# A change to a kernel

A Trainium2 kernel in raw Bass. Each change is traced through the code before it is run; then its result is given, and at the end why.

## The inputs

From the reference program:

~~~python
kernel_name = 'mk_hybrid_d1_jaxref_r4_aa5c6a'
~~~

The reference program's inputs, by name, type and shape:

~~~text
L0_attn_a_x: float32 [4, 1024, 256]
L0_attn_a_M_init: float32 [256, 256]
L0_attn_a_eta_w: float32 [256]
L0_attn_a_eta_b: float32 [1]
L0_attn_a_alpha_w: float32 [256]
L0_attn_a_alpha_b: float32 [1]
L0_attn_a_gate_w: float32 [256]
L0_attn_a_gate_b: float32 [1]
L0_attn_a_vg_w1: float32 [256, 256]
L0_attn_a_vg_w2: float32 [256, 256]
L0_attn_b_Wqkv: float32 [768, 256]
L0_attn_b_bqkv: float32 [768]
L0_attn_b_Wo: float32 [256, 256]
L0_attn_b_bo: float32 [256]
L0_ffn_gate_w: float32 [8, 256]
L0_ffn_w_gate: float32 [8, 256, 352]
L0_ffn_w_up: float32 [8, 256, 352]
L0_ffn_w_down: float32 [8, 352, 256]
L0_ffn_sw_gate: float32 [256, 352]
L0_ffn_sw_up: float32 [256, 352]
L0_ffn_sw_down: float32 [352, 256]
L0_ffn_shared_gate_w: float32 [1, 256]
~~~

## The kernel

This version passes the check below. Parts that the changes do not touch are left out, as marked.

~~~python
import concourse.bass as bass
from concourse import mybir
from contextlib import ExitStack
F32 = mybir.dt.float32
I32 = mybir.dt.int32
U32 = mybir.dt.uint32
BF16 = mybir.dt.bfloat16
ALU = mybir.AluOpType
ACT = mybir.ActivationFunctionType
AX = mybir.AxisListType
P = 128
B, S, D = 4, 1024, 256
# ... lines 13 to 34 left out
def ffn_phase(nc, tag, X, stats, ident, ones, work, W, weights_loaded, xn_d, ys, store=None):
# ... lines 36 to 38 left out
    with ctx:
# ... lines 40 to 95 left out
        ps = [ctx.enter_context(nc.psum_tensor(f"{tag}_ps{i}", [P, 512], F32)) for i in range(8)]
# ... lines 97 to 210 left out
        def _(act):
# ... lines 212 to 238 left out
            def step(n, n0, u, k, i=0):
# ... lines 240 to 242 left out
                before = n0 + u - 1
                if NA <= before and (k == "routed" or before < LAST):
                    j = before - NA
# ... lines 246 to 257 left out
        def _(dve):
# ... lines 259 to 345 left out
            def one_hots(i):
                c = slice(i * PIECE, (i + 1) * PIECE)
# ... lines 348 to 445 left out
        def _(pe):
            def transpose_rows(bank, u):
                for k in range(KD):
                    last = nc.tensor.transpose(bank[:, k * P:(k + 1) * P], src[u][:, k * P:(k + 1) * P], ident[:, :])
# ... lines 450 to 491 left out
            def gate_up(n, u, e):
# ... lines 493 to 497 left out
                for half, (bank, done) in enumerate(((psG, g_done), (psU, u_done))):
                    for k in range(KD):
                        last = nc.tensor.matmul(bank[u][:, 0:I], srcT[u][:, k, :],
# ... lines 501 to 510 left out
            def down(n, u, e, before):
                pe.wait_ge(hidT_ready, n + 1)
                if before == "shared":
                    pe.wait_ge(d_used, n)
                elif before == "routed":
                    pe.wait_ge(y_ready, n - NA)
                elif before == "late":
# ... lines 518 to 562 left out
def memory_phase(nc, tag, X, x_loaded, stats, ident, ones, work, m0T, w1T, w2T, weights_loaded, rates_w, rates_b, gate_w, gate_b, later_loads):
# ... lines 564 to 566 left out
    with ctx:
# ... lines 568 to 604 left out
        ps = [ctx.enter_context(nc.psum_tensor(f"{tag}_ps{i}", [P, 512], F32)) for i in range(8)]
        psO = [ps[0:2], ps[2:4]]; psU = ps[4:6]; psE = ps[6]; psF = ps[7]
# ... lines 607 to 652 left out
        def _(act):
            nc.scalar.preload_act_table(ACT.Sqrt)
            def scales(b):
                tiles = slice(b * TB, (b + 1) * TB)
# ... lines 657 to 690 left out
            def step(tq, v, first=False):
# ... lines 692 to 695 left out
                for o in range(KD):
                    act.wait_ge(o_done, t * KD + (o + 1))
                    nc.scalar.copy(y[q][:, o, :, c, :], psO[c][o][:, 0:B * XC].rearrange("p (b x) -> p b x", b=B)[:, :, 0:CHUNK]
# ... lines 699 to 710 left out
        def _(dve):
# ... lines 712 to 714 left out
            def scales(b):
                tiles = slice(b * TB, (b + 1) * TB)
# ... lines 717 to 816 left out
            def step(tq, v, no_result, first=False):
# ... lines 818 to 821 left out
                for o in range(KD):
                    out = psO[v % 2][o][:, 0:B * XC].rearrange("p (b c) -> p b c", b=B)
# ... lines 824 to 895 left out
        def _(pe):
# ... lines 897 to 941 left out
            def first_memory(t, v, o):
                for k in range(KD):
                    nc.tensor.matmul(psO[v % 2][o][:, 0:B * XC], m0T[:, k, o * P:(o + 1) * P],
# ... lines 945 to 953 left out
                                     start=(k == 0), stop=False, skip_group_check=True)
            def result_outputs(tq, v, i):
                q = 0 if v >= 2 else 1
                b = v % 2 * 2 + i
                pe.wait_ge(y_scaled, tq * 4 + (2 if v >= 2 else 0))
                for o in range(KD):
                    last = nc.tensor.matmul(psF[:, o * P:(o + 1) * P], y[q][:, o, b, :, :].rearrange("p c s -> p (c s)"),
                                            ident[:, :], start=False, stop=(o == KD - 1), skip_group_check=True)
                last.then_inc(f_done, 1)
            def step(tq, v, no_result, first=False, last_step=False):
                t = tq * 4 + v
                q, c = v // 2, v % 2
                if not first:
                    pe.wait_ge(Erow_ready, t)
                for o in range(KD):
                    nc.tensor.matmul(psO[v % 2][o][:, 0:B * XC], Erow[:, o * P:(o + 1) * P],
                                     G[:, t, :, :].rearrange("p b c -> p (b c)"), start=False, stop=True).then_inc(o_done, 1)
                if not last_step:
                    if not first:
                        pe.wait_ge(ye_ready, t)
                    first_memory(t + 1, v + 1, 0)
                pe.wait_ge(y_copied, t * KD + KD)
                if not first:
                    pe.wait_ge(n2_ready, t)
                for j in range(KD):
                    for o in range(KD):
                        last = nc.tensor.matmul(psU[j][:, 0:B * CHUNK], w1T[:, o, j * P:(j + 1) * P],
                                                y[q][:, o, :, c, :], start=(o == 0), stop=(o == KD - 1))
                    last.then_inc(u_done, 1)
                if not last_step:
                    first_memory(t + 1, v + 1, 1)
                if not no_result:
                    result_hidden(tq, v, 0)
                    result_outputs(tq, v, 0)
                pe.wait_ge(hs_ready, t * KD + KD)
                for o in range(KD):
                    for j in range(KD):
                        last = nc.tensor.matmul(psE[:, o * B:(o + 1) * B], w2s[:, j, o * P:(o + 1) * P], hs[:, j, :],
                                                start=(j == 0), stop=(j == KD - 1))
                last.then_inc(e_done, 1)
                if not no_result:
                    result_hidden(tq, v, 1)
                pe.wait_ge(ET_ready, t + 1)
                for o in range(KD):
                    last = nc.tensor.matmul(psE[0:ROWS, D + o * P:D + (o + 1) * P], ET[:, o, :, :].rearrange("p t b -> p (t b)"),
                                            ident[:, :], start=True, stop=True)
                last.then_inc(ER_done, 1)
                pe.wait_ge(prods_ready, t + 1)
                nc.tensor.matmul(psU[1][:, 256:256 + 2 * B], ones[:, :], prods[:, :, :].rearrange("p q b -> p (q b)"),
                                 start=True, stop=True).then_inc(pq_done, 1)
                if not no_result:
                    result_outputs(tq, v, 1)
            for o in range(KD):
                first_memory(0, 0, o)
            for v in range(4):
                step(0, v, v < 2, v == 0)
            with pe.Fori(1, NC // 4 - 1) as tq:
                for v in range(4):
                    step(tq, v, False)
            for v in range(4):
                step(NC // 4 - 1, v, False, False, v == 3)
            for v in range(2):
                for i in range(2):
                    result_hidden(NC // 4, v, i)
                    result_outputs(NC // 4, v, i)
HEADS, HD = 16, 16
GROUP = 4
NG = HEADS // GROUP
CT = 4
CW = CT * P
NCH = TOKENS // CW
QT = S // P
HALF = 512
Q_PARTS = [0, 0, 0, 1, 1, 2]
K_PARTS = [0, 1, 2, 0, 1, 0]
KROWS = len(Q_PARTS) * HD
MROWS = KROWS + 3
VC = HD + 1
UNITS = QT * GROUP
SLOTS = 2 * QT
# ... lines 1034 to 1039 stand in the diff
        self.ks = [sb(f"ks{g}", [MROWS, GROUP, S], BF16) for g in range(NG)]
        self.va = [sb(f"va{g}", [P, QT, GROUP * VC]) for g in range(NG)]
        self.mx = [sb(f"mx{v}", [P, UNITS]) for v in range(2)]
        self.mxr = sb("mxr", [P, QT * GROUP])
        self.zeros = sb("zeros", [P, QT * GROUP])
        self.mx3 = sb("mx3", [P, QT, GROUP, 3], BF16)
        self.mxT = [sb(f"mxT{v}", [GROUP * 3, S], BF16) for v in range(2)]
        self.loaded = [sem(f"loaded{g}") for g in range(NG)]
        self.v_loaded = [sem(f"v_loaded{g}") for g in range(NG)]
        self.unit_done = sem("unit_done")
        self.unit_used = sem("unit_used")
        self.mx_ready = sem("mx_ready")
        self.mxT_done = sem("mxT_done")
        self.mxT_ready = sem("mxT_ready")
        self.mx_rows = [sem(f"mx_rows{g}") for g in range(NG)]
        self.rows_ready = sem("rows_ready")
def following(b, g):
    return (b, g + 1) if g + 1 < NG else (b + 1, 0)
def before(b, g, n):
    return b * (NG * n) + g * n
def load_group(sp, a, b, g, qk_d, v_d):
    for dst, w, parts in ((a.qs, 0, Q_PARTS), (a.ks, 1, K_PARTS)):
        for i, part in enumerate(parts):
            sp.dma_start(dst[g][i * HD:(i + 1) * HD, :, :],
                         qk_d[w, part, b, g * GROUP * HD:(g + 1) * GROUP * HD, :]
                         .rearrange("(r d) t -> d r t", d=HD)).then_inc(a.loaded[g], 16)
    sp.dma_start(a.va[g][:, :, :], v_d[b, g, :, :, :]).then_inc(a.v_loaded[g], 16)
def by_columns(nc, out, stationary, moving):
    for j in range(0, P, 32):
        last = nc.tensor.matmul(out[j:j + 32, :], stationary[:, j:j + 32], moving, start=True, stop=True,
                                tile_position=(0, j), skip_group_check=True)
    return last
def maximum_products(nc, a, bank, g, v):
    q, r = divmod(v, GROUP)
    for h in range(2):
        product = by_columns(nc, bank[:, h, :], a.qs[g][0:KROWS, r, q * P:(q + 1) * P],
                             a.ks[g][0:KROWS, r, h * HALF:(h + 1) * HALF])
    return product
def maximum_reduction(nc, a, bank, g, v):
    return nc.vector.tensor_reduce(a.mx[g % 2][:, v:v + 1], bank[:, :, :].rearrange("p h k -> p (h k)"), AX.X, ALU.max)
def maximum_parts(nc, pool, a, g, found):
    pool.wait_ge(*found)
    mx = a.mx[g % 2]
    part = lambda i: a.mx3[:, :, :, i].rearrange("p q r -> p (q r)")
    nc.gpsimd.tensor_tensor(part(0), mx[:, :], a.zeros[:, :], ALU.add)
    pool.drain()
    nc.gpsimd.tensor_tensor(a.mxr[:, :], mx[:, :], part(0), ALU.subtract)
    pool.drain()
    nc.gpsimd.tensor_copy(part(1), a.mxr[:, :])
    pool.drain()
    nc.gpsimd.tensor_tensor(part(2), a.mxr[:, :], part(1), ALU.subtract).then_inc(a.mx_ready, 1)
def maxima_rows(nc, pe, a, bank, identb, b, g, v, bank_free):
    pe.wait_ge(a.mx_ready, before(b, g, 1) + 1)
    if bank_free is not None:
        pe.wait_ge(*bank_free)
    for q in range(QT // 2):
        last = nc.tensor.matmul(bank[0:GROUP * 3, q * P:(q + 1) * P],
                                a.mx3[:, v * (QT // 2) + q, :, :].rearrange("p r c -> p (r c)"),
                                identb[:, :], start=True, stop=True)
    last.then_inc(a.mxT_done, 1)
def maxima_out(nc, act, a, bank, b, g, v):
    act.wait_ge(a.mxT_done, before(b, g, 2) + (v + 1))
    nc.scalar.copy(a.mxT[g % 2][:, v * HALF:(v + 1) * HALF], bank[0:GROUP * 3, :]).then_inc(a.mxT_ready, 1)
def place_rows(sp, a, b, g):
    sp.wait_ge(a.mxT_ready, before(b, g, 2) + 2)
    for r in range(GROUP):
        sp.dma_start(a.qs[g][KROWS:MROWS, r, :], a.mxT[g % 2][r * 3:(r + 1) * 3, :]).then_inc(a.mx_rows[g], 16)
def attention_phase(nc, tag, X, stats, ident, identb, wqk, wv, bqk, bv, bo, weights_loaded, qk_d, v_d, O):
    ctx = ExitStack()
    sems = []
    ctx.callback(release, nc, sems)
    with ctx:
        sb = lambda n, s, d=F32: ctx.enter_context(nc.sbuf_tensor(f"{tag}_{n}", s, d))
        sem = lambda n: new_semaphore(nc, sems, f"{tag}_{n}")
        a = HandedOn(sb, sem)
        qkv_phase(nc, f"{tag}_qkv", X, stats, ident, identb, wqk, wv, bqk, bv, bo, weights_loaded, a, qk_d, v_d)
        scores_phase(nc, f"{tag}_scores", ident, identb, a, qk_d, v_d, O)
def qkv_phase(nc, tag, X, stats, ident, identb, wqk, wv, bqk, bv, bo, weights_loaded, a, qk_d, v_d):
    ctx = ExitStack()
    sems = []
    ctx.callback(release, nc, sems)
    with ctx:
# ... lines 1122 to 1129 left out
        vt = [[sb(f"vt{u}{j}", [P, HEADS, VC]) for j in range(CT)] for u in range(2)]
        ps = [ctx.enter_context(nc.psum_tensor(f"{tag}_ps{i}", [P, 512], F32)) for i in range(6)]
        psT, psQ, psV = ps[0:2], ps[2:4], ps[4:6]
        psS = ctx.enter_context(nc.psum_tensor(f"{tag}_psS", [P, 2, HALF], F32))
# ... lines 1134 to 1148 left out
        def _(sp):
            for c in range(NCH):
# ... lines 1151 to 1156 left out
                for j in range(CT):
                    sp.wait_ge(v_ready, c * CT + j + 1)
                    sp.dma_start(v_d[b, :, :, half * CT + j, :].rearrange("g p c -> p g c"),
                                 vt[u][j][:, :, :].rearrange("p (g h) c -> p g (h c)", g=NG)).then_inc(v_stored[u], 16)
# ... lines 1161 to 1166 left out
                if 1 <= c < 1 + NG:
# ... lines 1168 to 1172 left out
        def _(pool):
            nc.gpsimd.memset(a.zeros[:, :], 0.0).then_inc(a.rows_ready, 1)
            pool.wait_ge(a.rows_ready, 1)
            for g in range(NG):
# ... lines 1177 to 1222 left out
        def _(dve):
            nc.vector.memset(eps[:, :], EPS)
            for u in range(2):
                for j in range(CT):
                    nc.vector.memset(vt[u][j][:, :, HD:VC], 1.0)
# ... lines 1228 to 1273 left out
                last.then_inc(T_done, 1)
            def maxima(c, i):
                for g, v in early_maxima(c, i):
                    if v == 0:
                        pe.wait_ge(a.loaded[g], 16 * 2 * len(Q_PARTS))
                    if (g, v) != (0, 0):
                        pe.wait_ge(a.unit_used, g * UNITS + v)
                    maximum_products(nc, a, psS, g, v).then_inc(a.unit_done, 1)
            rows_in(0)
            pe.wait_ge(*weights_loaded)
            for c in range(NCH):
                u = c % 2
                pe.wait_ge(xT_ready, c + 1)
                for m in range(NM):
                    if c * NM + m >= 2:
                        pe.wait_ge(rest_ready, c * NM + m - 1)
                    for k in range(KD):
                        last = nc.tensor.matmul(psQ[m % 2][:, :], wqk[:, k, m * P:(m + 1) * P], xT[u][:, k, :],
                                                start=(k == 0), stop=(k == KD - 1))
                    last.then_inc(qk_done, 1)
                    maxima(c, m)
                if c == NCH - 1:
                    for v in range(2):
                        maxima_rows(nc, pe, a, psT[v], identb, 0, 0, v, None)
                if c + 1 < NCH:
                    rows_in(c + 1)
                for j in range(CT):
                    if c * CT + j >= 2:
                        pe.wait_ge(v_ready, c * CT + j - 1)
                    for k in range(KD):
                        last = nc.tensor.matmul(psV[j % 2][:, 0:D], xT[u][:, k, j * P:(j + 1) * P], wv[:, k, :],
                                                start=(k == 0), stop=(k == KD - 1))
                    last.then_inc(v_done, 1)
                    maxima(c, NM + j)
def taken_along(b, g, s):
    nb, ng = following(b, g)
    first = (s + LEAD) % SLOTS * SHARE
    if s >= SLOTS - LEAD:
        nb, ng = following(nb, ng)
    return nb, ng, range(first, first + SHARE) if in_range(nb, ng) else ()
def in_range(b, g):
    return not (isinstance(b, int) and b >= B)
MAX_T = (SLOTS - LEAD, SLOTS - LEAD + 1)
SUMS_T = (2, QT + 2)
def units_before(b, g, s):
    uses = lambda g, s: len(taken_along(b, g, s)[2]) + (s in SUMS_T)
    here = sum(uses(gg, x) for gg in range(g) for x in range(SLOTS)) + sum(uses(g, x) for x in range(s))
    return b * (NG * (UNITS + len(SUMS_T))) + here, here % 2
def exps_of(b, g):
    uses = []
    for s in range(SLOTS):
        uses += [(s, r) for r in range(GROUP)]
        if s in MAX_T and in_range(*following(b, g)):
            uses.append(MAX_T.index(s))
    return uses
def scores_phase(nc, tag, ident, identb, a, qk_d, v_d, O):
    ctx = ExitStack()
    sems = []
    ctx.callback(release, nc, sems)
    with ctx:
        sb = lambda n, s, d=F32: ctx.enter_context(nc.sbuf_tensor(f"{tag}_{n}", s, d))
        sem = lambda n: new_semaphore(nc, sems, f"{tag}_{n}")
        qs, ks, va, loaded, v_loaded = a.qs, a.ks, a.va, a.loaded, a.v_loaded
        mxT_ready, mx_rows = a.mxT_ready, a.mx_rows
        pt = [sb(f"pt{v}", [P, GROUP, HALF]) for v in range(2)]
        osb = [sb(f"osb{h}", [P, HALF]) for h in range(2)]
        rden = [sb(f"rden{h}", [P, QT // 2, GROUP]) for h in range(2)]
        psS = [ctx.enter_context(nc.psum_tensor(f"{tag}_psS{h}", [P, 2, HALF], F32)) for h in range(2)]
        psE = [ctx.enter_context(nc.psum_tensor(f"{tag}_psE{h}", [P, HALF], F32)) for h in range(E_BANKS)]
        psO = ctx.enter_context(nc.psum_tensor(f"{tag}_psO", [P, HALF], F32))
        psO_cleared = sem("psO_cleared")
        s_done = sem("s_done"); s_used = sem("s_used")
        e_done = sem("e_done"); p_ready = sem("p_ready"); pv_done = sem("pv_done")
        o_ready = sem("o_ready")
        EARLY = 4
        exps_before = lambda b, g, s, r: before(b, g, SLOTS * GROUP) + (s * GROUP + r)
        block = ctx.enter_context(nc.Block())
        @block.sync
        def _(sp):
            def group(b, g, last):
# ... lines 1354 to 1360 stand in the diff
                    group(b, g, False)
            for g in range(NG):
                group(B - 1, g, True)
        @block.gpsimd
        def _(pool):
            def parts(b, g):
                maximum_parts(nc, pool, a, following(b, g)[1], (s_used, units_before(b, g, SLOTS - LEAD)[0]))
            with pool.Fori(0, B - 1) as b:
                for g in range(NG):
                    parts(b, g)
            for g in range(NG - 1):
                parts(B - 1, g)
        @block.scalar
        def _(act):
            nc.scalar.preload_act_table(ACT.Exp)
            def exps(b, g, s, r, first=False):
# ... lines 1377 to 1397 stand in the diff
                        maxima_out(nc, act, a, psE[exps_of(b, g).index(v) % E_BANKS], *following(b, g), v)
            slots(0, 0, range(EARLY), first=True)
            with act.Fori(0, B - 1) as b:
                for g in range(NG):
                    slots(b, g, range(EARLY, SLOTS))
                    slots(*following(b, g), range(EARLY))
            for g in range(NG):
                slots(B - 1, g, range(EARLY, SLOTS), last=g == NG - 1)
                if g + 1 < NG:
                    slots(B - 1, g + 1, range(EARLY))
            sums_out(B - 1, NG - 1, 1)
        @block.vector
        def _(dve):
            nc.vector.memset(psO[:, :], 0.0).then_inc(psO_cleared, 1)
            def divide(b, g, h, use, bank):
                dve.wait_ge(s_done, use + 1)
                view = psS[bank][:, 0, :].rearrange("p (t r c) -> p t r c", r=GROUP, c=32)
                nc.vector.reciprocal(rden[h][:, :, :], view[:, :, :, HD])
                dve.drain()
                tiles = bass.ds(b * QT + h * (QT // 2), QT // 2)
                nc.vector.tensor_tensor(O[:, tiles, g * GROUP * HD:(g + 1) * GROUP * HD]
                                        .rearrange("p t (r c) -> p t r c", c=HD), view[:, :, :, 0:HD],
                                        rden[h][:, :, :, None].to_broadcast([P, QT // 2, GROUP, HD]),
                                        ALU.mult).then_inc(s_used, 1)
            def slots(b, g, which, first=False):
                for s in which:
                    use, bank = units_before(b, g, s)
                    nb, ng, which_max = taken_along(b, g, s)
                    for v in which_max:
                        dve.wait_ge(s_done, use + 1)
                        maximum_reduction(nc, a, psS[bank], ng, v).then_inc(s_used, 1)
                        use, bank = use + 1, 1 - bank
                    if s == SUMS_T[0] and not first:
                        divide(*(b, g - 1) if g else (b - 1, NG - 1), 1, use, bank)
                    elif s == SUMS_T[0]:
                        dve.wait_ge(s_done, use + 1)
                        dve.drain().then_inc(s_used, 1)
                    if s == SUMS_T[1]:
                        divide(b, g, 0, use, bank)
            slots(0, 0, range(EARLY), first=True)
            with dve.Fori(0, B - 1) as b:
                for g in range(NG):
                    slots(b, g, range(EARLY, SLOTS))
                    slots(*following(b, g), range(EARLY))
            for g in range(NG):
                slots(B - 1, g, range(EARLY, SLOTS))
                if g + 1 < NG:
                    slots(B - 1, g + 1, range(EARLY))
            use, bank = units_before(B - 1, NG - 1, SLOTS)
            divide(B - 1, NG - 1, 1, use, bank)
        @block.tensor
        def _(pe):
            def bank_of_exps(b, g, use, first=False):
                uses = exps_of(b, g)
                if use < E_BANKS:
                    if not first:
                        pe.wait_ge(p_ready, before(b, g, SLOTS * GROUP) + (use - E_BANKS + 1))
                elif isinstance(uses[use - E_BANKS], tuple):
                    pe.wait_ge(p_ready, exps_before(b, g, *uses[use - E_BANKS]) + 1)
                else:
                    pe.wait_ge(mxT_ready, before(*following(b, g), 2) + (uses[use - E_BANKS] + 1))
                return psE[use % E_BANKS]
            def scores(b, g, s, r, first=False):
                half, kt = divmod(s, QT)
# ... lines 1462 to 1477 stand in the diff
                if not (first and use < 2):
                    pe.wait_ge(s_used, use - 1)
                maximum_products(nc, a, psS[bank], ng, v).then_inc(s_done, 1)
            def sums_T(b, g, h, use, bank):
                pe.wait_ge(o_ready, before(b, g, 2) + (h + 1))
                pe.wait_ge(s_used, use - 1)
                for q in range(QT // 2):
                    last = nc.tensor.transpose(psS[bank][:, 0, q * P:(q + 1) * P], osb[h][:, q * P:(q + 1) * P], ident[:, :])
                last.then_inc(s_done, 1)
            def slots(b, g, which, first=False, last=False):
                nb, ng = following(b, g)
                pb, pg = (b, g - 1) if g else (b - 1, NG - 1)
                for s in which:
                    use, bank = units_before(b, g, s)
                    mb, mg, units = taken_along(b, g, s)
                    if s == 0:
# ... lines 1494 to 1513 stand in the diff
                        pe.wait_ge(s_used, use - 1)
                        pe.drain().then_inc(s_done, 1)
                    if s == SUMS_T[1]:
                        sums_T(b, g, 0, use, bank)
                    if s in MAX_T and not last:
                        v = MAX_T.index(s)
                        maxima_rows(nc, pe, a, bank_of_exps(b, g, exps_of(b, g).index(v)), identb, nb, ng, v, None)
            pe.wait_ge(psO_cleared, 1)
            slots(0, 0, range(EARLY), first=True)
            with pe.Fori(0, B - 1) as b:
                for g in range(NG):
                    slots(b, g, range(EARLY, SLOTS))
                    slots(*following(b, g), range(EARLY))
            for g in range(NG):
# ... lines 1528 to 1534 stand in the diff
    ctx = ExitStack()
    sems = []
    ctx.callback(release, nc, sems)
    with ctx:
        sb = lambda n, s, d=F32: ctx.enter_context(nc.sbuf_tensor(f"{tag}_{n}", s, d))
        sem = lambda n: new_semaphore(nc, sems, f"{tag}_{n}")
        o = [sb(f"o{u}", [P, D]) for u in range(4)]
        oT = [sb(f"oT{u}", [P, KD, P]) for u in range(2)]
        psT = [ctx.enter_context(nc.psum_tensor(f"{tag}_psT{u}", [P, 512], F32)) for u in range(2)]
        psY = [ctx.enter_context(nc.psum_tensor(f"{tag}_psY{u}", [P, 512], F32)) for u in range(2)]
        o_copied = sem("o_copied"); T_done = sem("T_done"); oT_ready = sem("oT_ready"); y_done = sem("y_done"); y_used = sem("y_used")
        block = ctx.enter_context(nc.Block())
        @block.scalar
        def _(act):
            def rows_out(t, u):
                act.wait_ge(T_done, t + 1)
                nc.scalar.copy(oT[u % 2][:, :, :].rearrange("p k t -> p (k t)"), psT[u % 2][:, 0:D]).then_inc(oT_ready, 1)
            for u in range(4):
                nc.scalar.copy(o[u][:, :], O[:, u, :]).then_inc(o_copied, 1)
            with act.Fori(0, NT // 4 - 1) as tt:
                for u in range(4):
                    rows_out(tt * 4 + u, u)
                    nc.scalar.copy(o[u][:, :], O[:, tt * 4 + (u + 4), :]).then_inc(o_copied, 1)
            for u in range(4):
                rows_out(NT - 4 + u, u)
        @block.vector
        def _(dve):
            with dve.Fori(0, NT // 4) as tt:
                for u in range(4):
                    t = tt * 4 + u
                    dve.wait_ge(y_done, t + 1)
                    nc.vector.tensor_tensor(X[:, t, :], X[:, t, :], psY[u % 2][:, 0:D], ALU.add).then_inc(y_used, 1)
                    dve.wait_ge(y_used, t + 1)
                    nc.vector.bn_stats(stats[:, t, :], X[:, t, :])
        @block.tensor
        def _(pe):
            def transposes(t, u, first=False):
                pe.wait_ge(o_copied, t + 1)
                if not first:
                    pe.wait_ge(oT_ready, t - 1)
                for k in range(KD):
                    last = nc.tensor.transpose(psT[u % 2][:, k * P:(k + 1) * P], o[u][:, k * P:(k + 1) * P], ident[:, :])
                last.then_inc(T_done, 1)
            def product(t, u, first=False):
                pe.wait_ge(oT_ready, t + 1)
                if not first:
                    pe.wait_ge(y_used, t - 1)
                for k in range(KD):
                    last = nc.tensor.matmul(psY[u % 2][:, 0:D], oT[u % 2][:, k, :], wo[:, k, :],
                                            start=(k == 0), stop=(k == KD - 1))
                last.then_inc(y_done, 1)
            transposes(0, 0, True)
            pe.wait_ge(*weights_loaded)
            for t in range(3):
                transposes(t + 1, t + 1, t == 0)
                product(t, t, t < 2)
            with pe.Fori(0, NT // 4 - 1) as tt:
                for u in range(4):
                    t = tt * 4 + (3 + u)
                    transposes(t + 1, u)
                    product(t, (3 + u) % 4)
            product(NT - 1, 3)
def memory_moe_attention_moe_kernel(nc, x, m0T, w1T, w2T, rates_w, rates_b, gate_w, gate_b,
                                    gate_up, down_a, down_b, router, wqk, wv, wo, bqk, bv, bo, out):
    ctx = ExitStack()
    with ctx:
        def alloc(where, name, shape, dtype=F32):
            return where.enter_context(nc.sbuf_tensor(name, shape, dtype))
        X = alloc(ctx, "X", [P, NT, D])
        stats = alloc(ctx, "stats", [P, NT, 6])
        ident = alloc(ctx, "ident", [P, P]); identb = alloc(ctx, "identb", [P, P], BF16)
        ones = alloc(ctx, "ones", [P, P])
        work = alloc(ctx, "work", [P, NT, D])
        W = {"router": alloc(ctx, "W_router", [P, KD, E + 1])}
        Wqk = alloc(ctx, "Wqk", [P, KD, 2 * D]); Wv = alloc(ctx, "Wv", [P, KD, D])
        Bqk = alloc(ctx, "Bqk", [P, 2 * KD]); Bv = alloc(ctx, "Bv", [P, D]); Bo = alloc(ctx, "Bo", [P, D])
        xn_d = nc.dram_tensor("normalised_rows", [TOKENS, D], F32).ap()
        ys = nc.dram_tensor("expert_rows", [ROWS_ALL + SLOTS_ALL, D], F32).ap()
        qk_d = nc.dram_tensor("query_key_parts", [2, 3, B, D, S], BF16).ap()
        v_d = nc.dram_tensor("values", [B, NG, P, QT, GROUP * VC], F32).ap()
# ... lines 1615 to 1622 left out
        with first_half:
# ... lines 1624 to 1639 left out
            with nc.Block() as block:
                @block.sync
                def _(sp):
                    for q, loaded in enumerate(x_loaded):
                        tiles = slice(q * NT // len(x_loaded), (q + 1) * NT // len(x_loaded))
# ... lines 1645 to 1723 left out
~~~

## The check

Each version is built for the chip and then run in the instruction-level simulator with its race detector on. The run must end, and the outputs must be finite and agree with the reference within bounds. A version can fail by a data race, a semaphore race, a deadlock, NaN or inf, wrong values, a read of memory that it has not written, or a refusal by the build. The simulator fills memory that was never written with NaN and refuses most reads of bytes that still belong to an earlier tile.

## Change 1, to the kernel above

~~~diff
--- before.py
+++ after.py
@@ -1034,6 +1034,7 @@
 SHARE = UNITS // SLOTS
 LEAD = 4
 E_BANKS = 3
+PV_COLS = HALF // 2
 class HandedOn:
     def __init__(self, sb, sem):
         self.qs = [sb(f"qs{g}", [MROWS, GROUP, S], BF16) for g in range(NG)]
@@ -1354,7 +1355,7 @@
                 if not (last and g == NG - 1):
                     place_rows(sp, a, *following(b, g))
                 if not last:
-                    sp.wait_ge(pv_done, before(b, g, SLOTS) + SLOTS)
+                    sp.wait_ge(pv_done, before(b, g, 2 * SLOTS) + 2 * SLOTS)
                     load_group(sp, a, b + 1, g, qk_d, v_d)
             with sp.Fori(0, B - 1) as b:
                 for g in range(NG):
@@ -1377,21 +1378,19 @@
                 use = exps_of(b, g).index((s, r))
                 act.wait_ge(e_done, exps_before(b, g, s, r) + 1)
                 if not first:
-                    act.wait_ge(pv_done, before(b, g, SLOTS) + (s - 1))
+                    act.wait_ge(pv_done, before(b, g, 2 * SLOTS) + 2 * (s - 1))
                 nc.scalar.activation(pt[s % 2][:, r, :], psE[use % E_BANKS][:, :], ACT.Exp,
                                      scale=HD ** -0.5).then_inc(p_ready, 1)
             def sums_out(b, g, h):
-                act.wait_ge(pv_done, before(b, g, SLOTS) + (h + 1) * QT)
+                act.wait_ge(pv_done, before(b, g, 2 * SLOTS) + 2 * (h + 1) * QT)
                 nc.scalar.copy(osb[h][:, :], psO[:, :]).then_inc(o_ready, 1)
             def slots(b, g, which, first=False, last=False):
                 for s in which:
-                    for r in (0, 1):
-                        exps(b, g, s, r, first and s < 2)
-                    if s == 0 and not first:
+                    if s == 1 and not first:
                         sums_out(*(b, g - 1) if g else (b - 1, NG - 1), 1)
-                    if s == QT:
+                    if s == QT + 1:
                         sums_out(b, g, 0)
-                    for r in (2, 3):
+                    for r in range(GROUP):
                         exps(b, g, s, r, first and s < 2)
                     if s in MAX_T and not last:
                         v = MAX_T.index(s)
@@ -1462,16 +1461,18 @@
                 bank = bank_of_exps(b, g, exps_of(b, g).index((s, r)), first)
                 by_columns(nc, bank[:, :], ks[g][0:MROWS, r, kt * P:(kt + 1) * P],
                            qs[g][0:MROWS, r, half * HALF:(half + 1) * HALF]).then_inc(e_done, 1)
-            def sums(b, g, s, first=False):
+            def sums(b, g, s, part, first=False):
                 half, kt = divmod(s, QT)
-                pe.wait_ge(p_ready, exps_before(b, g, s, GROUP))
-                if s == 0:
-                    pe.wait_ge(v_loaded[g], b * 16 + 16)
-                if kt == 0 and not first:
+                if part == 0:
+                    pe.wait_ge(p_ready, exps_before(b, g, s, GROUP))
+                    if s == 0:
+                        pe.wait_ge(v_loaded[g], b * 16 + 16)
+                if kt == 0 and part == 0 and not first:
                     pe.wait_ge(o_ready, before(b, g, 2) + half)
+                cols = slice(part * PV_COLS, (part + 1) * PV_COLS)
                 for r in range(GROUP):
-                    last = nc.tensor.matmul(psO[32 * r:32 * r + VC, :], va[g][:, kt, r * VC:(r + 1) * VC],
-                                            pt[s % 2][:, r, :], start=(kt == 0), stop=(kt == QT - 1),
+                    last = nc.tensor.matmul(psO[32 * r:32 * r + VC, cols], va[g][:, kt, r * VC:(r + 1) * VC],
+                                            pt[s % 2][:, r, cols], start=(kt == 0), stop=(kt == QT - 1),
                                             tile_position=(0, 32 * r), skip_group_check=True)
                 last.then_inc(pv_done, 1)
             def unit(b, g, s, ng, v, use, bank, first=False):
@@ -1494,20 +1495,18 @@
                         pe.wait_ge(mx_rows[g], b * (16 * GROUP) + 16 * GROUP)
                     if s == SLOTS - LEAD and units:
                         pe.wait_ge(loaded[mg], mb * (16 * 12) + 16 * 12)
-                    for v in units[0:1]:
-                        unit(b, g, s, mg, v, use, bank, first)
-                        use, bank = use + 1, 1 - bank
-                    for r in (0, 1):
-                        scores(b, g, s, r, first and s == 0)
-                    for v in units[1:2]:
-                        unit(b, g, s, mg, v, use, bank, first)
-                        use, bank = use + 1, 1 - bank
-                    if s >= 1:
-                        sums(b, g, s - 1, first and s == 1)
-                    elif not first:
-                        sums(pb, pg, SLOTS - 1)
-                    for r in (2, 3):
-                        scores(b, g, s, r, first and s == 0)
+                    def earlier_sums(part):
+                        if s >= 1:
+                            sums(b, g, s - 1, part, first and s == 1)
+                        elif not first:
+                            sums(pb, pg, SLOTS - 1, part)
+                    for part in range(2):
+                        scores(b, g, s, 2 * part, first and s == 0)
+                        for v in units[part:part + 1]:
+                            unit(b, g, s, mg, v, use, bank, first)
+                            use, bank = use + 1, 1 - bank
+                        scores(b, g, s, 2 * part + 1, first and s == 0)
+                        earlier_sums(part)
                     if s == SUMS_T[0] and not first:
                         sums_T(pb, pg, 1, use, bank)
                     elif s == SUMS_T[0]:
@@ -1528,7 +1527,8 @@
                 slots(B - 1, g, range(EARLY, SLOTS), last=g == NG - 1)
                 if g + 1 < NG:
                     slots(B - 1, g + 1, range(EARLY))
-            sums(B - 1, NG - 1, SLOTS - 1)
+            for part in range(2):
+                sums(B - 1, NG - 1, SLOTS - 1, part)
             use, bank = units_before(B - 1, NG - 1, SLOTS)
             sums_T(B - 1, NG - 1, 1, use, bank)
 def out_projection_phase(nc, tag, X, stats, ident, wo, weights_loaded, O):
~~~

### Trace

1. Hunks in diff order.
 - `PV_COLS = HALF // 2` = 256, a new constant.
 - SP: the wait before `load_group` becomes `pv_done >= before(b, g, 32) + 32`.
 - ACT `exps`: the `pv_done` wait is rescaled to `2 * (s - 1)`; this guards `pt[s % 2]`.
 - ACT `sums_out`: the wait becomes `2 * (h + 1) * QT`. It moves from the middle of slots 0 and QT to the start of slots 1 and QT+1; touches `psO`, `osb`, `o_ready`.
 - PE `sums`: gains `part`, writes `psO[32r:32r+17, cols]` from `pt[..., cols]`; `start=(kt == 0)` is kept; `pv_done` rises once per part.
 - PE `slots`: scores, maximum units and sums are interleaved anew; banks `psE`, `psS`, `psO`.
 - PE tail: two final `sums` parts.

2. Sizes. SLOTS = 2 * QT = 16, UNITS = 32, SHARE = 2. Each slot's sums now raise `pv_done` by 2, so a group adds 32 and `before(b, g, 2 * SLOTS)` is its base. SP waits for 32 above that base, which is the increment of slot 15, part 1. Before it PE has issued every read of `va[g]` and every score of (b, g); the Trainium skill says that matmuls complete in program order. The reload of `va[g]`, `qs[g]` and `ks[g]` is ordered.

3. Is `pt[s % 2]` overwritten early? At s=2 ACT waits for base+2, which is both parts of slot 0's sums, the readers of `pt[0]`. At s=9 it waits for base+16, slots 0 to 7, and `pt[1]` was last read by slot 7. At s=0 of the next group it waits for base-2, which is 30 in the previous group, slots 0 to 14; `pt[0]` was last read by slot 14. At s=1 it waits for base+0, through slot 15. In the other direction, part 0 waits `p_ready >= exps_before(b, g, s, GROUP)`, all four exponentials, and part 1 follows on the same queue. This closes.

4. Can the moved `sums_out` deadlock? Take the boundary into group g, slot 0. PE runs scores r=0, a unit, scores r=1, then part 0 of the old slot 15, whose exponentials ACT issued in its previous slot. Scores r=2 use bank 2 after old exponentials. Scores r=3 are use 3, waiting for `exps(0, 0)`, which ACT now issues with nothing in between. Then part 1 brings the old group to 32.
 ACT's slot 0 exponentials need only 30. At slot 1 ACT waits for 32, copies `psO`, and raises `o_ready`. PE's slot 1 scores r=0 and r=1 are uses 4 and 5, waiting for uses 1 and 2, from ACT's slot 0. Its part 0 waits for `o_ready >= before(b, g, 2) + 0`, supplied by that copy. No cycle appears there.

5. The middle boundary: PE in slot 8 performs both parts of slot 7, reaching base+16. ACT at s=9 waits exactly for 16 and copies. PE in slot 9 sums slot 8 (half=1, kt=0), first waiting for `before(b, g, 2) + 1`. `sums_T(b, g, 0)` at slot 10 waits for the same value. At slot 2, `sums_T` of the previous group waits for `before + 2`, given at ACT slot 1. At the end ACT waits for 32 in the last group and the two-part loop delivers it. In the very first group `first` skips `sums_out` at s=1, and PE skips its wait at s=1. All counts agree.

6. Does `psO` collide between ACT and PE? Only the kt=0, part 0 instruction waits for `o_ready`; part 1 is behind it on PE. ACT's copy starts only after both parts of kt=7. The next PE write into `psO` is that guarded part 0. The DVE memset is ordered by `psO_cleared`. `osb[h]` is rewritten after a `pv_done` increment issued later on PE than the old `sums_T` read of it. No bank conflict.

7. Does the new unit order break the `psS` count? For s=5, part 0 takes `units[0:1]` and part 1 `units[1:2]`. `use, bank = use + 1, 1 - bank` is kept after each, in the same sequence DVE follows, and each unit waits `s_used >= use - 1`. An empty tuple gives empty slices. `earlier_sums` reads `s`, `b`, `g`, not `use`, and is called within its own iteration. For slot 12, scores use 48 to 51 and the maxima 52; score (13, 2) is use 55 and waits for use 52 through `mxT_ready`, raised by ACT at the end of slot 12. PE's maxima row precedes it. This also runs through.

8. Operand legality of the new slices: `cols` is 0:256 or 256:512, fp32, 1 KiB inside one 2 KiB bank; output partitions start at 0, 32, 64, 96, matching `tile_position=(0, 32 * r)`. `skip_group_check=True` remains, so the group check is skipped. Every `pt` column was written by the exponential, which covers all 512.

9. What does `start=(kt == 0)` do now that one bank has two column groups? The Trainium skill's PSUM page states that a matmul with `first_mm` clears the written bits over the whole 2 KiB bank × the written quadrants, whichever bytes it writes, and that a second group's `first_mm` makes the first group's next matmul overwrite. Take quadrant r=0, half 0:
 - slot 0, part 0: start=True, bits of all 512 columns clear; columns 0:256 receive the key tile 0 product and their bits are set.
 - slot 0, part 1: start=True, the bits of all 512 columns clear again, 0:256 included. Data stay. Columns 256:512 are written and set.
 - slot 1, part 0: start=False, the bits of columns 0:256 are clear, so the product of key tile 1 overwrites that of tile 0 and sets the bits.
 - slot 1, part 1: start=False, bits of 256:512 are set, so it adds correctly.
 - slots 2 to 7: both parts add.
 At the copy, columns 0:256 hold key tiles 1 to 7 only; columns 256:512 hold all eight.

10. Could something rescue this? Four r values sit in different quadrants, so each loses its own tile 0 in the same way. The DVE memset of `psO` affects data, not bits, and the tile 0 values are really overwritten. Half 1 repeats it at slots 8 and 9. Before the change a single start=True instruction per quadrant covered all 512 columns, so no second group existed. The loss is independent of schedule, since PE order is fixed.

11. Effect on the result: row HD of each head's 17 is the denominator (the ones column of `va`), and it loses tile 0 as well. `divide` then yields softmax over keys 128 to 1023 for queries 0:256 of each half, half of all queries, in every head and batch. The denominator is still a sum of seven tiles of positive exponentials, so a finite result is expected rather than NaN. Leaving out 128 of 1024 keys changes the averages appreciably; these pass into `X` and the later FFN, where routing may amplify them. The tolerance is not in the printed code.

12. Weighing: semaphores, slot reuse and bank ownership close in steps 2 to 8. The certain fault on every schedule is the second `start=True` in `psO` (step 9), which raises no error and no race. The forecast is finite but wrong values.

Verdict before the run: it gives wrong values (chance of passing: 4 in 100).

### Result

The version produced NaN or inf.

~~~text
NonfiniteError: att_scores_rden0 has 768 nonfinite elements, 2.34375%
~~~

## Trying a fix

Step 9 found this fault. `att_scores_rden0` is `rden[0]`, the reciprocal in `divide(..., 0, ...)`; likely its 768 nonfinite elements are reciprocals of denominators whose remaining exponentials underflow to zero without key tile 0. Part 1 needs `start=False`: part 0 already clears its columns' bits.

~~~diff
--- before.py
+++ after.py
@@ -1473,5 +1473,5 @@
                 for r in range(GROUP):
                     last = nc.tensor.matmul(psO[32 * r:32 * r + VC, cols], va[g][:, kt, r * VC:(r + 1) * VC],
-                                            pt[s % 2][:, r, cols], start=(kt == 0), stop=(kt == QT - 1),
+                                            pt[s % 2][:, r, cols], start=(kt == 0 and part == 0), stop=(kt == QT - 1),
                                             tile_position=(0, 32 * r), skip_group_check=True)
                 last.then_inc(pv_done, 1)
~~~

Part 0 of key tile 0 clears each quadrant's whole bank once. Part 1 then finds clear bits in columns 256 to 511 and overwrites old data, while columns 0 to 255 keep their bits, so tile 1 adds. No wait, count or space changes. The remaining risk is that the nonfinite values have another source, since the trace expected finite ones; the printed counts and bank orders show none. Chance of passing: 92 in 100.

The patched version passed the check.

The run confirms that limiting the start flag to part 0 is enough for this check; the patched version was not run on a chip. It does not show which denominators had failed, or that underflow made them so; the try marks that as likely. The patch cures the fault, adds no wait, and gives up no part of the change: both column halves keep their own `pv_done` increment.

## Why change 1 failed

The deciding rule is the one that step 9 takes from the Trainium skill's PSUM page: the start flag acts on a whole bank in each written quadrant, not on the written columns. Before the change one matmul per quadrant covered all 512 columns of `psO`, so its start flag had no other columns' bits to clear.

The route from the lost tile to the nonfinite result is inferred: where a query's largest score lay in key tile 0, the other exponentials, taken relative to the maximum over all keys, can underflow to zero. A chip would lose tile 0 in columns 0 to 255 too.

The trace in hindsight. Steps 9 and 10 found the cause correctly; step 11 went wrong. It said "The denominator is still a sum of seven tiles of positive exponentials, so a finite result is expected rather than NaN." Positivity in exact arithmetic was assumed to survive fp32.

The printed code gave reason to doubt this. `maximum_parts` and `place_rows` feed the maximum over all keys into extra rows of `qs`, and the exponential is taken of those scores. Only a key at or near the maximum guarantees a term near 1. Once tile 0 is dropped, nothing bounds the remaining sum away from zero. After the copy into `osb` and the transpose in `sums_T`, that row goes into a reciprocal, which turns a zero into inf. Step 12 carried the finite result into its forecast.

The counts in steps 2 to 8 agree with the code, and the patched version passed without a change to any of them.

To carry over. When an accumulation is split by columns within a PSUM bank and the parts are open at the same time, set the start flag only on the first matmul of each round in each bank and quadrant. A later start flag there does no harm once no earlier part has anything left to add. If a lost term can hold the softmax maximum, follow the denominator to its reciprocal before forecasting finite values.
